# A change to a kernel

A Trainium2 kernel in raw Bass. Each change is traced through the code before it is run; then its result is given, and at the end why.

## The inputs

From the reference program:

~~~python
kernel_name = 'mk_conv_seq_d2_conv_nchw64_dc40f8'
~~~

The reference program's inputs, by name, type and shape:

~~~text
x: float32 [4, 64, 80, 80]
L0_conv_mask: float32 [1, 1, 80, 80]
L1_conv_mask: float32 [1, 1, 80, 80]
~~~

## The kernel

This version passes the check below. Parts that the changes do not touch are left out, as marked.

~~~python
from contextlib import ExitStack
import concourse.bass as bass
from concourse import mybir
F32 = mybir.dt.float32
F16 = mybir.dt.float16
ALU = mybir.AluOpType
ACT = mybir.ActivationFunctionType
AX = mybir.AxisListType
LAYERS, IMAGES, C, SIDE = 2, 4, 64, 80
UNITS = LAYERS * IMAGES
HALF = SIDE // 2
STRIPS, TILES = 3, 14
PITCH = HALF + 1
TW = STRIPS * PITCH
FROWS = TILES + 2
FLEN = FROWS * TW + 4
WRAP = 2 * PITCH
GLEN = TW + TILES * TW + WRAP
PAIRS = TILES // 2
P_CHUNKS = [(0, 4), (4, 4), (8, 3), (11, 3)]
S_CHUNKS = [(0, 3), (3, 4), (7, 3), (10, 4)]
NK = len(P_CHUNKS)
SLOTS = NK * PAIRS
NB = NK * TILES
SHIFT_PARTS = [(0, 112), (112, TW - 1)]
STRIP_PARTS = [(0, 80), (80, WRAP)]
BIG = 1.0e30
FREE = 2
SFREE = 4
LSE_FIRST = 4
MASK_AT, MASK_SUM = 8000, 10000
EXP_AND_LN = 6
FIRST = 2
BODY = range(FIRST, FIRST + SLOTS)
LEAD = 4
AHEAD = 2
def score_list(s):
    if s < 16:
        return [s - FIRST]
    if s < 21:
        return [14, 15] if s == 16 else [s - 1]
    if s < SLOTS:
        return [20, 21] if s == 21 else [s]
    return []
def tile_blocks(j, par):
    k, t = j // PAIRS, 2 * (j % PAIRS) + par
    s0, w = S_CHUNKS[k]
    return w, w if t < s0 else max(0, t // 2 * 2 - s0) if t < s0 + w else 0
def contextual_attention(nc, x, mask0, mask1, ident, valid, out):
    mid = nc.dram_tensor("mid", (IMAGES, C, SIDE, SIDE), F32, kind="Internal").ap()
    with ExitStack() as ctx:
        def sb(name, shape, dt):
            return ctx.enter_context(nc.sbuf_tensor(name, shape, dt))
        def ps(name, shape):
            return ctx.enter_context(nc.psum_tensor(name, shape, F32))
        def sem(name):
            return ctx.enter_context(nc.semaphore(name))
        G = sb("G", [TW, TILES * GLEN], F32)
        HL = sb("HL", [128, FLEN], F16)
        LH = sb("LH", [128, FLEN], F16)
        H1 = sb("H1", [128, FLEN], F16)
        HV = sb("HV", [128, FLEN], F16)
        XP = sb("XP", [128, TILES * STRIPS, 2 * PITCH], F32)
        B = sb("B", [TW, TILES * 2 * 128], F32)
        SQ = sb("SQ", [128, FLEN], F32)
        HS = SQ[64:128, 0:FLEN // 2].bitcast(F16)
        LS = SQ[64:128, FLEN // 2:FLEN].bitcast(F16)
        RB = sb("RB", [TW, TILES * TW], F32)
        SH = sb("SH", [TW, SFREE, 4 * TW], F32)
        SHJ = sb("SHJ", [TW, 4 * TW], F32)
        Z = sb("Z", [TW, 2 * FREE, 4 * TW], F32)
        S = sb("S", [TW, 2 * FREE, 4 * TW], F32)
        OSB = sb("OSB", [128, 4 * STRIPS, 2 * PITCH], F32)
        idn = sb("idn", [128, 128], F32)
        band = sb("band", [TW, TW], F32)
        ones = sb("ones", [64, 1], F32)
        vld = sb("vld", [TW, TILES], F32)
# ... lines 78 to 80 left out
        mmc = sb("mmc", [TW, LAYERS, TILES], F32)
# ... lines 82 to 89 left out
        R = sb("R", [TW, TILES], F32)
        RA = sb("RA", [TW, UNITS * TILES], F32)
# ... lines 92 to 95 left out
        df = sb("df", [TW, NK * TILES], F32)
        ed = sb("ed", [TW, NK * TILES], F32)
# ... lines 98 to 103 left out
        psM = ps("psM", [128, 512])
# ... lines 105 to 107 left out
        mask_in = sem("mask_in")
        mask_step = sem("mask_step")
        mask_cols = sem("mask_cols")
        mask_ready = sem("mask_ready")
        feat_in = sem("feat_in")
        image_in = sem("image_in")
        h_inner = sem("h_inner")
        h_made = sem("h_made")
        l_inner = sem("l_inner")
        l_made = sem("l_made")
        f_in = sem("f_in")
        sq_made = sem("sq_made")
        r_step = sem("r_step")
# ... lines 121 to 132 left out
        s_read = sem("s_read")
        act_gate = sem("act_gate")
        dve_gate = sem("dve_gate")
        pe_gate = sem("pe_gate")
        pool_gate = sem("pool_gate")
# ... lines 138 to 140 left out
        lse_rows = sem("lse_rows")
        wrap_made = sem("wrap_made")
        arg_made = sem("arg_made")
        y_made = sem("y_made")
        sh_in = [sem(f"sh_in{i}") for i in range(SFREE)]
        shj_in = sem("shj_in")
        y1_made = sem("y1_made")
        z_made = sem("z_made")
        z_used = sem("z_used")
        o_read = sem("o_read")
        stored = sem("stored")
        R_STEPS = 10
        LSE_STEPS = 12
        SQ_STEPS = 3
        CLEARED = 8
        N_F = 8
        ROW_BANK = [psB[0:TW, 1, :], psB[0:TW, 1, :], psM[0:TW, :], psB[0:TW, 0, :]]
        def p_cols(k, wrap=False):
            s0, n = P_CHUNKS[k]
            return (s0 + 1) * TW, n * TW + (WRAP if wrap and k == NK - 1 else 0)
        def arg_tiles(i):
            return [(2 * i + TILES - 1) % TILES, 2 * i]
        def place(u, v, s):
            unit = u if s < SLOTS else v
            return None if unit is None else (unit, s % SLOTS // PAIRS, s % PAIRS)
        def out_parts(k):
            s0, n = P_CHUNKS[k]
            for j in range(STRIPS):
                q = [TILES * j + s for s in range(s0, s0 + n + (k == NK - 1)) if s > 0 or j == 0]
                for a in range(2):
                    rows = [r for r in q if 1 - a <= r <= HALF - a]
                    if rows:
                        yield a, j, rows[0] - TILES * j - s0, len(rows), rows[0] - 1 + a
        N_OUT = [len(list(out_parts(k))) for k in range(NK)]
        block = ctx.enter_context(nc.Block())
        @block.sync
        def _(sp):
            def load_rows(src, a, done):
                rows = src.rearrange("c (h two) w -> two c h w", two=2)[1 - a]
                v = XP[64 * a:64 * a + 64, :, :].rearrange("p (t j) w -> p j t w", j=STRIPS)
                for j in range(STRIPS):
                    lo, hi = max(TILES * j, 1 - a), min(TILES * (j + 1), HALF + 1 - a)
                    h = lo - 1 + a
                    sp.dma_start(v[:, j, lo - TILES * j:hi - TILES * j, 1:1 + SIDE],
                                 rows[:, h:h + hi - lo, :]).then_inc(done, 16)
            def load_features(u, w, src):
                if u is not None:
                    sp.wait_ge(b_made, (u + 1) * PAIRS)
                    sp.sem_inc(sp_gate, 1)
                load_rows(src, 1, feat_in)
            def xp_read(w):
                sp.wait_ge(h_inner, w + 1)
                sp.sem_inc(sp_gate, 1)
                sp.wait_ge(sq_made, (w + 1) * SQ_STEPS)
                sp.sem_inc(sp_gate, 1)
                sp.wait_ge(l_inner, w + 1)
                sp.sem_inc(sp_gate, 1)
            def load_image(u, w, src):
                if w is not None:
                    xp_read(w)
                else:
                    sp.wait_ge(b_made, (u + 1) * PAIRS)
                    sp.sem_inc(sp_gate, 1)
                for a in range(2):
                    load_rows(src, a, image_in)
            def lay_out_features(w):
                n = FLEN
                sp.wait_ge(h_made, 2 * (w + 1))
                sp.sem_inc(sp_gate, 1)
                sp.wait_ge(l_made, 2 * (w + 1))
                for dst, src in ((HL[0:64, :], HS), (HL[64:128, :], LS), (LH[0:64, :], LS), (LH[64:128, :], HS),
                                 (H1[0:64, :], HS), (H1[64:128, 0:n - 1], HS[:, 1:n]),
                                 (HV[0:64, :], HS), (HV[64:128, 0:n - TW], HS[:, TW:n])):
                    sp.dma_start(dst, src).then_inc(f_in, 16)
            def store_chunk(u, k, dst):
                sp.wait_ge(o_read, (u * NK + k + 2) * 2)
                v = OSB[:, :, :].rearrange("p (s j) w -> p j s w", j=STRIPS)
                for a, j, s, n, h in out_parts(k):
                    rows = dst.rearrange("c (h two) w -> two c h w", two=2)[1 - a]
                    sp.dma_start(rows[:, h:h + n, :],
                                 v[64 * a:64 * a + 64, j, s:s + n, 1:1 + SIDE]).then_inc(stored, 16)
            def shift_pair(at):
                u, k, i = at
                c0, n = p_cols(k)
                for j, t in enumerate(arg_tiles(i)):
                    o = k * TILES + 2 * i + j
                    sp.wait_ge(y_made, u * NB + o + 1)
                    sp.wait_ge(y1_made, u * NB + o + 1)
                    for p0, p1 in SHIFT_PARTS:
                        g = t * GLEN + c0
                        sp.dma_start(SH[p0 + 1:p1 + 1, o % SFREE, 1:n], G[p0:p1, g:g + n - 1]).then_inc(sh_in[o % SFREE], 16)
            def shift_strip(at):
                u, k, i = at
                c0, n = p_cols(k, True)
                sp.wait_ge(y1_made, u * NB + k * TILES + 1 + SFREE)
                sp.sem_inc(sp_gate, 1)
                sp.wait_ge(z_made, u * SLOTS + k * PAIRS + 1)
                above = (TILES - 1) * GLEN + c0 - TW
                for p0, p1 in STRIP_PARTS:
                    sp.dma_start(SHJ[PITCH + p0:PITCH + p1, 0:n], G[p0:p1, above:above + n]).then_inc(shj_in, 16)
            def body(u, v, w, feat_src, image_src, dst):
                for s in BODY:
                    if s == 3 and w is not None:
                        load_features(u, w, feat_src)
                    if s == 9 and v is not None:
                        load_image(u, w, image_src)
                    if s == SLOTS and w is not None:
                        sp.wait_ge(g_ready, (v + 1) * NB)
                        sp.sem_inc(sp_gate, 1)
                        lay_out_features(w)
                    at = place(u, v, s + LEAD)
                    if at:
                        shift_pair(at)
                    at = place(u, v, s + 2)
                    if at and at[2] == 0:
                        shift_strip(at)
                    if u is not None:
                        for k in range(NK - 1):
                            if s == PAIRS * (k + 1) + 1:
                                store_chunk(u, k, dst)
                        if s == SLOTS + 1:
                            store_chunk(u, NK - 1, dst)
            def one(tensor, b):
                if isinstance(b, int):
                    return tensor[b]
                return tensor[bass.ds(b, 1)].rearrange("o c h w -> (o c) h w")
            sp.sem_inc(stored, 16)
            sp.wait_ge(xp_cleared, 1)
            load_rows(x[0], 1, feat_in)
            sp.dma_start(idn[:, :], ident).then_inc(const_in, 16)
            sp.dma_start(vld[:, :], valid).then_inc(const_in, 16)
            for layer, m in enumerate((mask0, mask1)):
                sp.dma_start(G[layer:layer + 1, 0:SIDE * SIDE],
                             m.rearrange("o c h w -> (o c) (h w)")).then_inc(mask_in, 16)
            sp.wait_ge(cleared, CLEARED)
            sp.sem_inc(sp_gate, 1)
            lay_out_features(0)
            xp_read(0)
            body(None, 0, 1, one(x, 1), one(x, 0), None)
            with sp.Fori(0, 2) as b:
                body(b, b + 1, b + 2, one(x, b + 2), one(x, b + 1), one(mid, b))
            body(2, 3, 4, one(mid, 0), one(x, 3), one(mid, 2))
            body(3, 4, 5, one(mid, 1), one(mid, 0), one(mid, 3))
            with sp.Fori(0, 2) as b:
                body(b + 4, b + 5, b + 6, one(mid, b + 2), one(mid, b + 1), one(out, b))
            body(6, 7, None, None, one(mid, 3), one(out, 2))
            body(7, None, None, None, None, one(out, 3))
            sp.wait_ge(stored, (UNITS * sum(N_OUT) + 1) * 16)
        @block.tensor
        def _(pe):
            pe.sem_inc(z_used, 2)
            pe.wait_ge(const_in, 32)
            pe.wait_ge(cleared, CLEARED)
            def row_squares(v, w):
                pe.wait_ge(sq_made, (w + 1) * SQ_STEPS)
                pe.sem_inc(pe_gate, 1)
                if v is not None:
                    pe.wait_ge(r_rows, v * 4 + 3)
                for r in range(FROWS):
                    last = pe.matmul(psM[0:TW, r:r + 1], SQ[0:64, r * TW:(r + 1) * TW], ones[:, :],
                                     start=True, stop=True)
                last.then_inc(norm_cols, 1)
            def band_sums(v, w):
                pe.wait_ge(r_step, w * R_STEPS + 3)
                pe.matmul(psM[0:TW, 0:TILES], band[:, :], qv[:, :],
                          start=True, stop=True).then_inc(norm_cols, 1)
            def spread(dst, col, t0, t1):
                for i, t in enumerate(range(t0, t1)):
                    last = pe.transpose(dst[:, i * TW:(i + 1) * TW], col[:, t:t + 1].to_broadcast([TW, TW]),
                                        idn[0:TW, 0:TW])
                return last
            def scale_rows(u, v, g):
                pe.wait_ge(r_step, (v + 1) * R_STEPS)
                if u is not None:
                    pe.sem_inc(pe_gate, 1)
                    if g == 2:
                        pe.wait_ge(b_made, (u + 1) * PAIRS)
                    else:
                        pe.wait_ge(arg_made, u * NB + (3 if g == 3 else NK) * TILES)
                if g == 1:
                    pe.sem_inc(pe_gate, 1)
                    pe.wait_ge(r_rows, v * 4 + 1)
                spread(ROW_BANK[g], R, 4 * g, min(4 * g + 4, TILES)).then_inc(r_psum, 1)
            def lse_row(v, w, k):
                pe.wait_ge(lse_dve, v * LSE_STEPS + (LSE_STEPS // 2 if k == 0 else LSE_STEPS))
                pe.sem_inc(pe_gate, 1)
                if k == 0:
                    pe.wait_ge(r_rows, v * 4 + 4)
                elif k == 1 and w is not None:
                    pe.wait_ge(r_rows, w * 4 + 2)
                else:
                    pe.wait_ge(arg_made, v * NB + (k - 1) * TILES)
                s0, n = P_CHUNKS[k]
                spread(psB[0:TW, k % 2, :], lse, s0, s0 + n).then_inc(lse_rows, 1)
            def block_group(v, w, g):
# ... lines 336 to 344 left out
                for t in (2 * g, 2 * g + 1):
                    for b in range(2):
                        xt = XP[:, t * STRIPS:(t + 1) * STRIPS, :].rearrange("p r w -> p (r w)")[:, b:2 * TW:2]
                        o = (t % 2 * 2 + b) * 128
                        last = pe.transpose(psM[0:TW, o:o + 128], xt, idn[:, :])
                last.then_inc(blk_psum, 1)
            TERMS = [(HL, LH, dy, dx) for dy in range(3) for dx in range(3)]
            TERMS += [(H1, H1, dy, 0) for dy in range(3)]
            TERMS += [(HV, HV, 0, 2), (HL, HL, 2, 2)]
            def score_tile(v, j, par):
# ... lines 355 to 365 left out
                for i, (st, mv, dy, dx) in enumerate(TERMS if n else ()):
                    lo, p = (s0 + stored + dy) * TW + dx, (t + dy) * TW + dx
                    last = pe.matmul(psG[0:TW, par, stored * TW:w * TW], st[:, p:p + TW], mv[:, lo:lo + n],
                                     start=i == 0, stop=i == len(TERMS) - 1)
                last.then_inc(g_ready, 1)
            def paste_tile(at, s, j):
                u, k, i = at
# ... lines 373 to 380 left out
                for b in range(2):
                    o = (2 * t + b) * 128
                    last = pe.matmul(psO[:, b, 0:n], B[:, o:o + 128], Z[:, 2 * (s % 2) + j, 0:n],
                                     start=t == 0, stop=t == TILES - 1)
                if j == 1:
                    last.then_inc(z_used, 1)
            def body(u, v, w):
                for s in BODY:
                    at = place(u, v, s)
                    pairs = score_list(s) if v is not None else []
                    if s == 4 and v is not None:
                        scale_rows(u, v, 2)
                    if s == 18 and v is not None:
                        scale_rows(u, v, 3)
                    if s == 5 and u is not None:
                        lse_row(u, v, 2)
                    if s == 10 and u is not None:
                        lse_row(u, v, 3)
                    if s == FIRST and v is not None:
                        pe.wait_ge(f_in, (v + 1) * N_F * 16)
                        pe.sem_inc(pe_gate, 1)
                    if pairs:
                        score_tile(v, pairs[0], 0)
                    if at:
                        paste_tile(at, s, 0)
                    if pairs:
                        score_tile(v, pairs[0], 1)
                    if len(pairs) == 2:
                        score_tile(v, pairs[1], 0)
                    if at:
                        paste_tile(at, s, 1)
                    if len(pairs) == 2:
                        score_tile(v, pairs[1], 1)
                    if s == 24 and v is not None:
                        lse_row(v, w, 0)
                    if w is not None:
                        if s == 8:
                            row_squares(v, w)
                        if s == 10:
                            band_sums(v, w)
                    if v is not None and 21 <= s <= SLOTS - 1:
                        block_group(v, w, s - 21)
                    if w is not None and s in (25, 26):
                        scale_rows(u, w, s - 25)
                if v is not None:
                    lse_row(v, w, 1)
            pe.wait_ge(mask_step, 6)
            for t in range(TILES):
                last = pe.matmul(psM[0:TW, 2 * t:2 * t + 2], G[0:LAYERS, MASK_AT + t * TW:MASK_AT + (t + 1) * TW],
                                 idn[0:LAYERS, 0:LAYERS], start=True, stop=True)
            last.then_inc(mask_cols, 1)
            pe.wait_ge(mask_ready, 1)
            pe.sem_inc(pe_gate, 1)
            row_squares(None, 0)
            band_sums(None, 0)
            scale_rows(None, 0, 0)
            scale_rows(None, 0, 1)
            body(None, 0, 1)
            with pe.Fori(0, UNITS - 2) as u:
                body(u, u + 1, u + 2)
            body(UNITS - 2, UNITS - 1, None)
            body(UNITS - 1, None, None)
        @block.scalar
        def _(act):
            act.add_instruction(mybir.InstLoadActFuncSet(name=nc.get_next_instruction_name(), engine=act.engine,
                                                         act_func_set_id=EXP_AND_LN))
            act.sem_inc(even_read, 1)
# ... lines 448 to 450 left out
            def high_features(v, w):
                act.wait_ge(feat_in, (w + 1) * STRIPS * 16)
                if v is not None:
                    act.sem_inc(act_gate, 1)
                    act.wait_ge(f_in, (v + 1) * N_F * 16)
                inner = HS[:, TW:TW * (TILES + 1)].rearrange("p (r w) -> p r w", w=PITCH)[:, :, 1:1 + HALF]
                act.activation(inner, XP[64:128, :, 1:1 + SIDE:2], ACT.Copy).then_inc(h_inner, 1)
                act.wait_ge(h_inner, w + 1)
                act.activation(HS[:, PITCH:TW], HS[:, TILES * TW:TILES * TW + WRAP], ACT.Copy).then_inc(h_made, 1)
                act.activation(HS[:, (TILES + 1) * TW:(TILES + 1) * TW + WRAP], HS[:, TW + PITCH:2 * TW],
                               ACT.Copy).then_inc(h_made, 1)
            def squares(w):
                for at, strip, n in ((TW, 0, TILES * STRIPS), (PITCH, (TILES - 1) * STRIPS, STRIPS - 1),
                                     ((TILES + 1) * TW, 1, STRIPS - 1)):
                    act.activation(SQ[0:64, at:at + n * PITCH].rearrange("p (r w) -> p r w", w=PITCH)[:, :, 1:1 + HALF],
                                   XP[64:128, strip:strip + n, 1:1 + SIDE:2], ACT.Square).then_inc(sq_made, 1)
            def roots(w):
                act.wait_ge(r_step, w * R_STEPS + 4)
                act.activation(lnn[:, :], nsq[:, :], ACT.Ln).then_inc(root_made, 1)
                act.wait_ge(root_made, 2 * w + 1)
                act.activation(root[:, :], lnn[:, :], ACT.Exp, scale=0.5).then_inc(root_made, 1)
            def scale_rows(v, g):
                act.wait_ge(r_psum, v * 4 + g + 1)
                n = min(4, TILES - 4 * g) * TW
                act.activation(RB[:, 4 * g * TW:4 * g * TW + n], ROW_BANK[g][:, 0:n], ACT.Copy).then_inc(r_rows, 1)
            def block_group(u, v, g):
                if u is not None:
                    act.wait_ge(z_used, u * SLOTS + (NK - 1) * PAIRS + g + 1 + 2)
                    act.sem_inc(act_gate, 1)
                act.wait_ge(blk_psum, v * PAIRS + g + 1)
                act.activation(B[:, g * 512:(g + 1) * 512], psM[0:TW, :], ACT.Copy).then_inc(b_made, 1)
            def columns_free(u, j, par):
                k, i = j // PAIRS, j % PAIRS
                if u is not None:
                    if k == 0:
                        act.wait_ge(wrap_made, u * PAIRS + min(i + 2, PAIRS))
                        act.sem_inc(act_gate, 1)
                    act.wait_ge(z_made, u * SLOTS + k * PAIRS + min(i + par + 1, PAIRS) + 1)
                    act.sem_inc(act_gate, 1)
            def copy_scores(u, v, j, par):
                k, t = j // PAIRS, 2 * (j % PAIRS) + par
                s0, w = S_CHUNKS[k]
                columns_free(u, j, par)
                act.wait_ge(g_ready, v * NB + 2 * j + par + 1)
                c = t * GLEN + (s0 + 1) * TW
                act.activation(G[:, c:c + w * TW], psG[0:TW, par, 0:w * TW],
                               ACT.Copy).then_inc((even_read, odd_read)[par], 1)
            def score_sums(v, j):
# ... lines 499 to 501 left out
                for par in range(FREE):
# ... lines 503 to 507 left out
                    for m, y in enumerate(parts):
                        c = (k + m) * TILES + t
                        last = act.activation(y, y, ACT.Exp, bias=nm[:, k * TILES + t:k * TILES + t + 1],
                                              accum_out=sg[:, c:c + 1])
                    last.then_inc(s_read, 1)
            def softmax_pair(at):
                u, k, i = at
                c0, n = p_cols(k)
                for j, t in enumerate(arg_tiles(i)):
                    act.wait_ge(arg_made, u * NB + k * TILES + 2 * i + j + 1)
                    act.sem_inc(act_gate, 1)
                    y = G[:, t * GLEN + c0:t * GLEN + c0 + n]
                    act.activation(y, y, ACT.Exp, bias=nb[:, bass.ds(u * TILES + t, 1)]).then_inc(y_made, 1)
            def read_out(u, k):
                c = u * NK + k
                n = p_cols(k, True)[1]
                act.wait_ge(stored, (u * sum(N_OUT) + sum(N_OUT[:k]) + 1) * 16)
                act.sem_inc(act_gate, 1)
                act.wait_ge(z_used, u * SLOTS + (k + 1) * PAIRS + 2)
                for b in range(2):
                    act.activation(OSB[:, 0:n // PITCH, b:b + 2 * HALF + 1:2],
                                   psO[:, b, 0:n].rearrange("p (s w) -> p s w", w=PITCH)[:, :, 0:HALF + 1],
                                   ACT.Copy, scale=0.25).then_inc(o_read, 1)
            def lse_tiles(second):
                return slice(LSE_FIRST, TILES) if second else slice(0, LSE_FIRST)
            def by_chunk(a, second):
                return a[:, :].rearrange("p (k t) -> p k t", t=TILES)[:, :, lse_tiles(second)]
            def lse_exp(v, second):
                act.wait_ge(lse_dve, v * LSE_STEPS + (LSE_STEPS // 2 if second else 0) + 2)
                act.activation(by_chunk(ed, second), by_chunk(df, second), ACT.Exp).then_inc(lse_act, 1)
            def lse_log(v, second):
                act.wait_ge(lse_dve, v * LSE_STEPS + (LSE_STEPS // 2 if second else 0) + 4)
                t = lse_tiles(second)
                act.activation(lns[:, t], tot[:, t], ACT.Ln).then_inc(lse_act, 1)
            def body(u, v, w):
                for s in BODY:
                    at = place(u, v, s + LEAD)
                    pairs = score_list(s) if v is not None else []
                    if u is not None and s % PAIRS == 0 and s <= SLOTS:
                        read_out(u, s // PAIRS - 1)
                    for n, j in enumerate(pairs):
                        copy_scores(u, v, j, 0)
                        if at and n == 0 and s != 24:
                            softmax_pair(at)
                        copy_scores(u, v, j, 1)
                        if s == 23:
                            lse_exp(v, False)
                        if s == 24:
                            lse_log(v, False)
                        if j:
                            score_sums(v, j - 1)
                    if s == SLOTS and v is not None:
                        score_sums(v, SLOTS - 1)
                    if at and not pairs:
                        softmax_pair(at)
                    if s == SLOTS and v is not None:
                        lse_exp(v, True)
                    if s == SLOTS + 1 and v is not None:
                        lse_log(v, True)
                    if s == 24 and at:
                        softmax_pair(at)
                    if s == 4 and v is not None:
                        scale_rows(v, 2)
                    if s == 18 and v is not None:
                        scale_rows(v, 3)
                    if w is not None:
                        if s == 5:
                            high_features(v, w)
                        if s == 6:
                            squares(w)
                        if s == 12:
                            roots(w)
                        if s in (25, 26):
                            scale_rows(w, s - 25)
                    if v is not None and (NK - 1) * PAIRS <= s < SLOTS:
                        g = s - (NK - 1) * PAIRS
                        block_group(u, v, g)
            act.wait_ge(cleared, CLEARED)
            high_features(None, 0)
            squares(0)
            roots(0)
            scale_rows(0, 0)
            scale_rows(0, 1)
            act.wait_ge(mask_ready, 1)
            act.sem_inc(act_gate, 1)
            body(None, 0, 1)
            with act.Fori(0, UNITS - 2) as u:
                body(u, u + 1, u + 2)
            body(UNITS - 2, UNITS - 1, None)
            body(UNITS - 1, None, None)
        @block.vector
        def _(dve):
            for tile, value in ((HL[:, :].bitcast(F32), 0.0), (LH[:, :].bitcast(F32), 0.0), (H1[:, :].bitcast(F32), 0.0),
                                (HV[:, :].bitcast(F32), 0.0), (ones[:, :], 1.0), (SH[:, :, :], 0.0), (SHJ[:, :], 0.0)):
                dve.memset(tile, value).then_inc(cleared, 1)
            dve.sem_inc(z_made, 1)
            dve.sem_inc(y1_made, SFREE)
            def low_features(w):
                dve.wait_ge(h_inner, w + 1)
                inner = lambda a: a[:, TW:TW * (TILES + 1)].rearrange("p (r w) -> p r w", w=PITCH)[:, :, 1:1 + HALF]
                dve.tensor_tensor(inner(LS), XP[64:128, :, 1:1 + SIDE:2], inner(HS), ALU.subtract).then_inc(l_inner, 1)
                dve.wait_ge(l_inner, w + 1)
                dve.tensor_copy(LS[:, PITCH:TW], LS[:, TILES * TW:TILES * TW + WRAP]).then_inc(l_made, 1)
                dve.tensor_copy(LS[:, (TILES + 1) * TW:(TILES + 1) * TW + WRAP], LS[:, TW + PITCH:2 * TW]).then_inc(l_made, 1)
            def column_sums(w):
                dve.wait_ge(norm_cols, w * 2 + 1)
                dve.tensor_copy(qs[:, :], psM[0:TW, 0:FROWS]).then_inc(r_step, 1)
                dve.wait_ge(r_step, w * R_STEPS + 1)
                dve.tensor_tensor(qv[:, :], qs[:, 0:TILES], qs[:, 1:TILES + 1], ALU.add).then_inc(r_step, 1)
                dve.wait_ge(r_step, w * R_STEPS + 2)
                dve.tensor_tensor(qv[:, :], qv[:, :], qs[:, 2:TILES + 2], ALU.add).then_inc(r_step, 1)
            def squared_norms(w):
                dve.wait_ge(norm_cols, w * 2 + 2)
                dve.tensor_scalar(nsq[:, :], psM[0:TW, 0:TILES], 1e-8, None, ALU.max).then_inc(r_step, 1)
            def scales(v, w):
                at = w * R_STEPS
                dve.wait_ge(root_made, 2 * (w + 1))
                dve.reciprocal(rcp[:, :], root[:, :]).then_inc(r_step, 1)
                dve.wait_ge(r_step, at + 5)
                dve.tensor_tensor(quo[:, :], nsq[:, :], rcp[:, :], ALU.mult).then_inc(r_step, 1)
                dve.wait_ge(r_step, at + 6)
                dve.tensor_tensor(nrm2[:, :], quo[:, :], root[:, :], ALU.add).then_inc(r_step, 1)
                dve.wait_ge(r_step, at + 7)
                dve.reciprocal(rcp[:, :], nrm2[:, :]).then_inc(r_step, 1)
                dve.wait_ge(r_step, at + 8)
                if v is not None:
                    dve.sem_inc(dve_gate, 1)
                    dve.wait_ge(r_rows, (v + 1) * 4)
                mm = mm20[:, bass.ds(w * TILES, TILES)]
                dve.tensor_tensor(R[:, :], rcp[:, :], mm, ALU.mult).then_inc(r_step, 1)
                dve.tensor_tensor(RA[:, bass.ds(w * TILES, TILES)], rcp[:, :], mm, ALU.mult).then_inc(r_step, 1)
            def score_pair(v, j):
# ... lines 640 to 642 left out
                if i == 0 and k != 1:
                    dve.wait_ge(r_rows, v * 4 + max(k + 1, 2))
                    dve.sem_inc(dve_gate, 1)
                slot = 2 * (j % 2)
                for par, read in enumerate((even_read, odd_read)):
                    c = (2 * i + par) * GLEN + (s0 + 1) * TW
                    dve.wait_ge(s_read, v * NB + 2 * j + par + 1)
# ... lines 650 to 652 left out
                    dve.tensor_tensor_reduce(S[:, slot + par, 0:n], G[:, c:c + n], RB[:, s0 * TW:s0 * TW + n], 1.0, 0.0,
                                             ALU.mult, ALU.max, mx[:, slot + par:slot + par + 1]).then_inc(max_made, 1)
                dve.wait_ge(max_made, v * NB + 2 * j + 2)
                c = k * TILES + 2 * i
                dve.tensor_scalar(nm[:, c:c + 2], mx[:, slot:slot + 2], -1.0, None, ALU.mult).then_inc(neg_made, 1)
            def lse_tiles(second):
                return slice(LSE_FIRST, TILES) if second else slice(0, LSE_FIRST)
            def by_tile(a, second):
                return a[:, 0:NK * TILES].rearrange("p (k t) -> p t k", t=TILES)[:, lse_tiles(second), :]
            def by_chunk(a, second):
                return a[:, 0:NK * TILES].rearrange("p (k t) -> p k t", t=TILES)[:, :, lse_tiles(second)]
            def lse_max(v, second):
                at, t = v * LSE_STEPS + (LSE_STEPS // 2 if second else 0), lse_tiles(second)
                dve.wait_ge(neg_made, v * SLOTS + (NK - 1) * PAIRS + t.stop // 2)
                dve.tensor_reduce(nM[:, t], by_tile(nm, second), AX.X, ALU.min).then_inc(lse_dve, 1)
                dve.wait_ge(lse_dve, at + 1)
                dve.tensor_tensor(by_chunk(df, second), nM[:, t].unsqueeze(1).to_broadcast([TW, NK, t.stop - t.start]),
                                  by_chunk(nm, second), ALU.subtract).then_inc(lse_dve, 1)
            def lse_sum(v, second):
# ... lines 672 to 675 left out
                dve.tensor_tensor(own, own, sg[:, NK * TILES + t.start:NK * TILES + t.stop],
                                  ALU.add).then_inc(own_made, 1)
                dve.wait_ge(own_made, v * 2 + second + 1)
                dve.sem_inc(dve_gate, 1)
# ... lines 680 to 682 left out
                dve.wait_ge(lse_dve, at + 3)
                dve.tensor_reduce(tot[:, t], by_tile(df, second), AX.X, ALU.add).then_inc(lse_dve, 1)
            def lse_columns(v, second):
                at, t = v * LSE_STEPS + (LSE_STEPS // 2 if second else 0), lse_tiles(second)
                dve.wait_ge(lse_act, v * 4 + 2 * second + 2)
                dve.tensor_tensor(tot[:, t], lns[:, t], nM[:, t], ALU.subtract).then_inc(lse_dve, 1)
                dve.wait_ge(lse_dve, at + 5)
                dve.tensor_tensor(lse[:, t], tot[:, t], big[:, t], ALU.max).then_inc(lse_dve, 1)
            def argument_pair(at):
                u, k, i = at
                c0, n = p_cols(k)
                if i == 0:
                    dve.wait_ge(lse_rows, u * NK + k + 1)
                    dve.sem_inc(dve_gate, 1)
                for t in arg_tiles(i):
                    g = G[:, t * GLEN + c0:t * GLEN + c0 + n]
                    dve.scalar_tensor_tensor(out=g, in0=g, scalar=RA[:, bass.ds(u * TILES + t, 1)],
                                             in1=psB[0:TW, k % 2, 0:n],
                                             op0=ALU.mult, op1=ALU.subtract).then_inc(arg_made, 1)
            def add_shifted(at):
                u, k, i = at
                c0, n = p_cols(k)
                for j, t in enumerate(arg_tiles(i)):
                    o = k * TILES + 2 * i + j
                    dve.wait_ge(sh_in[o % SFREE], (u * (NB // SFREE) + o // SFREE + 1) * 16 * len(SHIFT_PARTS))
                    g = G[:, t * GLEN + c0:t * GLEN + c0 + n]
                    dve.tensor_tensor(g, g, SH[:, o % SFREE, 0:n], ALU.add).then_inc(y1_made, 1)
            def sum_pair(at, s):
                u, k, i = at
                c0, n = p_cols(k, True)
                slot = 2 * (s % 2)
                dve.wait_ge(y1_made, u * NB + k * TILES + min(2 * i + 3, TILES) + SFREE)
                dve.sem_inc(dve_gate, 1)
                if k == NK - 1 and i == 0:
                    dve.wait_ge(wrap_made, (u + 1) * PAIRS)
                    dve.sem_inc(dve_gate, 1)
                if i == 0:
                    dve.wait_ge(shj_in, (u * NK + k + 1) * 16 * len(STRIP_PARTS))
                    dve.sem_inc(dve_gate, 1)
                dve.wait_ge(z_used, u * SLOTS + k * PAIRS + i + 1)
                g = G[:, :].rearrange("p (t c) -> p t c", c=GLEN)
                if i == 0:
                    dve.tensor_tensor(Z[:, slot, 0:n], g[:, 0, c0:c0 + n], SHJ[:, 0:n], ALU.add)
                    dve.tensor_tensor(Z[:, slot + 1, 0:n], g[:, 1, c0:c0 + n], g[:, 0, c0 - TW:c0 - TW + n],
                                      ALU.add).then_inc(z_made, 1)
                else:
                    dve.tensor_tensor(Z[:, slot:slot + 2, 0:n], g[:, 2 * i:2 * i + 2, c0:c0 + n],
                                      g[:, 2 * i - 1:2 * i + 1, c0 - TW:c0 - TW + n], ALU.add).then_inc(z_made, 1)
            def body(u, v, w):
                for s in BODY:
                    at = place(u, v, s + LEAD)
                    if at and s != 24:
                        if s == SLOTS + 1:
                            lse_sum(v, True)
                        argument_pair(at)
                    at_y = place(u, v, s + AHEAD)
                    if at_y:
                        add_shifted(at_y)
                    at_z = place(u, v, s + 1)
                    if at_z:
                        sum_pair(at_z, s + 1)
                    if s == 23 and v is not None:
                        lse_max(v, False)
                    if s == 24 and v is not None:
                        lse_columns(v, False)
                    if s == SLOTS and v is not None:
                        lse_max(v, True)
                    if s == SLOTS + 1 and v is not None:
                        lse_columns(v, True)
                    if v is not None:
                        for j in score_list(s):
                            score_pair(v, j)
                    if s == 23 and v is not None:
                        lse_sum(v, False)
                    if s == 24 and at:
                        argument_pair(at)
                    if w is not None:
                        if s == 6:
                            low_features(w)
                        if s == 9:
                            column_sums(w)
                        if s == 11:
                            squared_norms(w)
                        if s == 20:
                            scales(v, w)
            dve.memset(G[0:LAYERS, MASK_AT:MASK_AT + FROWS * TW + 4], 0.0).then_inc(mask_step, 1)
            dve.wait_ge(mask_in, 32)
            dve.sem_inc(dve_gate, 1)
            dve.wait_ge(mask_step, 1)
            m = G[0:LAYERS, 0:SIDE * SIDE].rearrange("p (h w) -> p h w", w=SIDE)
            mf = G[0:LAYERS, MASK_AT:MASK_AT + FROWS * TW + 4]
            ms = G[0:LAYERS, MASK_SUM:MASK_SUM + FROWS * TW]
            f = mf[:, 0:FROWS * TW].rearrange("p (r j w) -> p j r w", j=STRIPS, w=PITCH)
            for j in range(STRIPS):
                lo, hi = max(TILES * j - 1, 0), min(TILES * j + TILES + 1, HALF)
                r = lo - (TILES * j - 1)
                last = dve.tensor_copy(f[:, j, r:r + hi - lo, 1:1 + HALF], m[:, 2 * lo:2 * hi:2, 0:SIDE:2])
            last.then_inc(mask_step, 1)
            wide, tall = FROWS * TW, TILES * TW
            dve.wait_ge(mask_step, 2)
            dve.tensor_tensor(ms[:, :], mf[:, 0:wide], mf[:, 1:wide + 1], ALU.add).then_inc(mask_step, 1)
            dve.wait_ge(mask_step, 3)
            dve.tensor_tensor(ms[:, :], ms[:, :], mf[:, 2:wide + 2], ALU.add).then_inc(mask_step, 1)
            dve.wait_ge(mask_step, 4)
            dve.tensor_tensor(mf[:, 0:tall], ms[:, 0:tall], ms[:, TW:TW + tall], ALU.add).then_inc(mask_step, 1)
            dve.wait_ge(mask_step, 5)
            dve.tensor_tensor(mf[:, 0:tall], mf[:, 0:tall], ms[:, 2 * TW:2 * TW + tall], ALU.add).then_inc(mask_step, 1)
            dve.wait_ge(const_in, 32)
            dve.tensor_tensor(band[:, :], idn[0:TW, 0:TW], idn[0:TW, 1:TW + 1], ALU.add).then_inc(mask_step, 1)
            dve.wait_ge(mask_step, 7)
            dve.tensor_tensor(band[:, :], band[:, :], idn[0:TW, 2:TW + 2], ALU.add).then_inc(mask_step, 1)
            dve.wait_ge(mask_cols, 1)
            dve.tensor_scalar(mmc[:, :, :], psM[0:TW, 0:LAYERS * TILES].rearrange("p (t l) -> p l t", l=LAYERS),
                              0.0, None, ALU.is_equal).then_inc(mask_ready, 1)
            dve.memset(G[:, :].rearrange("p (t c) -> p t c", c=GLEN)[:, :, 0:TW], 0.0)
            dve.wait_ge(mask_ready, 1)
            for layer in range(LAYERS):
                last = dve.tensor_tensor(mmc[:, layer, :], mmc[:, layer, :], vld[:, :], ALU.mult)
            last.then_inc(mask_ready, 1)
            dve.wait_ge(mask_ready, 2)
            for u in range(UNITS):
                at = slice(u * TILES, (u + 1) * TILES)
                dve.tensor_scalar(mm20[:, at], mmc[:, u // IMAGES, :], 20.0, None, ALU.mult).then_inc(mask_ready, 1)
                dve.tensor_scalar(nb[:, at], mmc[:, u // IMAGES, :], -1.0, BIG, ALU.add, ALU.mult).then_inc(mask_ready, 1)
            dve.tensor_scalar(big[:, :], vld[:, :], -2.0 * BIG, BIG, ALU.mult, ALU.add).then_inc(mask_ready, 1)
            dve.wait_ge(mask_ready, 2 + 2 * UNITS + 1)
            dve.sem_inc(dve_gate, 1)
            low_features(0)
            column_sums(0)
            squared_norms(0)
            scales(None, 0)
            body(None, 0, 1)
            with dve.Fori(0, UNITS - 2) as u:
                body(u, u + 1, u + 2)
            body(UNITS - 2, UNITS - 1, None)
            body(UNITS - 1, None, None)
        @block.gpsimd
        def _(pool):
            pool.memset(XP[:, :, :], 0.0).then_inc(xp_cleared, 1)
            pool.memset(SQ[:, :], 0.0).then_inc(cleared, 1)
            pool.wait_ge(cleared, CLEARED)
            pool.sem_inc(pool_gate, 1)
            def wrap(u, i):
                if i == 0 and not (isinstance(u, int) and u == 0):
                    pool.wait_ge(z_made, u * SLOTS + 1)
                    pool.sem_inc(pool_gate, 1)
                pool.wait_ge(y1_made, u * NB + 2 * i + 2 + SFREE)
                pool.sem_inc(pool_gate, 1)
                g = G[:, :].rearrange("p (t c) -> p t c", c=GLEN)
                g = g[:, 0::TILES - 1, :] if i == 0 else g[:, 2 * i - 1:2 * i + 1, :]
                pool.tensor_copy(g[:, :, GLEN - WRAP:GLEN], g[:, :, TW + PITCH:2 * TW]).then_inc(wrap_made, 1)
            def body(u, v):
                for s in BODY:
                    if s < 5 and u is not None:
                        wrap(u, s + 2)
                    if s >= SLOTS and v is not None:
                        wrap(v, 2 * (s - SLOTS))
                        wrap(v, 2 * (s - SLOTS) + 1)
            body(None, 0)
            with pool.Fori(0, UNITS - 1) as u:
                body(u, u + 1)
            body(UNITS - 1, None)
def kernel(x, L0_conv_mask, L1_conv_mask):
# ... lines 846 to 848 left out
    nc = bacc.Bacc("TRN2", target_bir_lowering=False, num_devices=1)
    rows = np.arange(TW) // PITCH * TILES
    valid = (rows[:, None] + np.arange(TILES)[None, :] < HALF) & (np.arange(TW) % PITCH < HALF)[:, None]
    arrays = {
        "x": np.ascontiguousarray(x),
        "mask0": np.ascontiguousarray(L0_conv_mask),
        "mask1": np.ascontiguousarray(L1_conv_mask),
        "ident": np.eye(128, dtype=np.float32),
        "valid": valid.astype(np.float32),
    }
    ins = [nc.dram_tensor(n, a.shape, mybir.dt.from_np(a.dtype), kind="ExternalInput").ap() for n, a in arrays.items()]
    out = nc.dram_tensor("out", (IMAGES, C, SIDE, SIDE), F32, kind="ExternalOutput").ap()
# ... lines 861 to 863 left out
~~~

## The check

Each version is built for the chip and then run in the instruction-level simulator with its race detector on. The run must end, and the outputs must be finite and agree with the reference within bounds. A version can fail by a data race, a semaphore race, a deadlock, NaN or inf, wrong values, a read of memory that it has not written, or a refusal by the build. The simulator fills memory that was never written with NaN and refuses most reads of bytes that still belong to an earlier tile.

## Change 1, to the kernel above

~~~diff
--- before.py
+++ after.py
@@ -28,7 +28,6 @@
 FREE = 2
 SFREE = 4
 LSE_FIRST = 4
-MASK_AT, MASK_SUM = 8000, 10000
 EXP_AND_LN = 6
 FIRST = 2
 BODY = range(FIRST, FIRST + SLOTS)
@@ -153,6 +152,9 @@
         LSE_STEPS = 12
         SQ_STEPS = 3
         CLEARED = 8
+        MROWS = HALF + 1
+        mrow = Z[0:MROWS, 2, 0:LAYERS * SIDE].rearrange("p (l w) -> p l w", w=SIDE)
+        mstrip = Z[0:MROWS, 0:LAYERS, 0:STRIPS * TW]
         N_F = 8
         ROW_BANK = [psB[0:TW, 1, :], psB[0:TW, 1, :], psM[0:TW, :], psB[0:TW, 0, :]]
         def p_cols(k, wrap=False):
@@ -171,6 +173,12 @@
                     rows = [r for r in q if 1 - a <= r <= HALF - a]
                     if rows:
                         yield a, j, rows[0] - TILES * j - s0, len(rows), rows[0] - 1 + a
+        def packs(which):
+            n = FLEN
+            parts = {"HL": ((HL[0:64, :], HS), (HL[64:128, :], LS)), "LH": ((LH[0:64, :], LS), (LH[64:128, :], HS)),
+                     "H1": ((H1[0:64, :], HS), (H1[64:128, 0:n - 1], HS[:, 1:n])),
+                     "HV": ((HV[0:64, :], HS), (HV[64:128, 0:n - TW], HS[:, TW:n]))}
+            return [part for name in which for part in parts[name]]
         N_OUT = [len(list(out_parts(k))) for k in range(NK)]
         block = ctx.enter_context(nc.Block())
         @block.sync
@@ -203,14 +211,11 @@
                     sp.sem_inc(sp_gate, 1)
                 for a in range(2):
                     load_rows(src, a, image_in)
-            def lay_out_features(w):
-                n = FLEN
+            def lay_out_features(w, which):
                 sp.wait_ge(h_made, 2 * (w + 1))
                 sp.sem_inc(sp_gate, 1)
                 sp.wait_ge(l_made, 2 * (w + 1))
-                for dst, src in ((HL[0:64, :], HS), (HL[64:128, :], LS), (LH[0:64, :], LS), (LH[64:128, :], HS),
-                                 (H1[0:64, :], HS), (H1[64:128, 0:n - 1], HS[:, 1:n]),
-                                 (HV[0:64, :], HS), (HV[64:128, 0:n - TW], HS[:, TW:n])):
+                for dst, src in packs(which):
                     sp.dma_start(dst, src).then_inc(f_in, 16)
             def store_chunk(u, k, dst):
                 sp.wait_ge(o_read, (u * NK + k + 2) * 2)
@@ -247,7 +252,7 @@
                     if s == SLOTS and w is not None:
                         sp.wait_ge(g_ready, (v + 1) * NB)
                         sp.sem_inc(sp_gate, 1)
-                        lay_out_features(w)
+                        lay_out_features(w, ("HL", "LH", "H1", "HV"))
                     at = place(u, v, s + LEAD)
                     if at:
                         shift_pair(at)
@@ -267,14 +272,15 @@
             sp.sem_inc(stored, 16)
             sp.wait_ge(xp_cleared, 1)
             load_rows(x[0], 1, feat_in)
+            sp.wait_ge(mask_step, 1)
+            for layer, m in enumerate((mask0, mask1)):
+                sp.dma_start(mrow[1:MROWS, layer, :],
+                             m.rearrange("o c (h two) w -> two (o c h) w", two=2)[0]).then_inc(mask_in, 16)
             sp.dma_start(idn[:, :], ident).then_inc(const_in, 16)
             sp.dma_start(vld[:, :], valid).then_inc(const_in, 16)
-            for layer, m in enumerate((mask0, mask1)):
-                sp.dma_start(G[layer:layer + 1, 0:SIDE * SIDE],
-                             m.rearrange("o c h w -> (o c) (h w)")).then_inc(mask_in, 16)
             sp.wait_ge(cleared, CLEARED)
             sp.sem_inc(sp_gate, 1)
-            lay_out_features(0)
+            lay_out_features(0, ("HL", "H1"))
             xp_read(0)
             body(None, 0, 1, one(x, 1), one(x, 0), None)
             with sp.Fori(0, 2) as b:
@@ -424,11 +430,15 @@
                         scale_rows(u, w, s - 25)
                 if v is not None:
                     lse_row(v, w, 1)
-            pe.wait_ge(mask_step, 6)
-            for t in range(TILES):
-                last = pe.matmul(psM[0:TW, 2 * t:2 * t + 2], G[0:LAYERS, MASK_AT + t * TW:MASK_AT + (t + 1) * TW],
-                                 idn[0:LAYERS, 0:LAYERS], start=True, stop=True)
+            pe.wait_ge(mask_step, 2)
+            for layer in range(LAYERS):
+                for j in range(STRIPS):
+                    last = pe.matmul(psM[0:TW, layer * FROWS:(layer + 1) * FROWS], mstrip[:, layer, j * TW:(j + 1) * TW],
+                                     idn[0:MROWS, TILES * j:TILES * j + FROWS], start=j == 0, stop=j == STRIPS - 1)
             last.then_inc(mask_cols, 1)
+            pe.wait_ge(mask_step, 7)
+            pe.matmul(psM[0:TW, 0:LAYERS * TILES], band[:, :], df[:, 0:LAYERS * TILES],
+                      start=True, stop=True).then_inc(mask_cols, 1)
             pe.wait_ge(mask_ready, 1)
             pe.sem_inc(pe_gate, 1)
             row_squares(None, 0)
@@ -585,6 +595,9 @@
             act.wait_ge(cleared, CLEARED)
             high_features(None, 0)
             squares(0)
+            act.wait_ge(l_made, 2)
+            for dst, src in packs(("LH", "HV")):
+                act.dma_start(dst, src).then_inc(f_in, 16)
             roots(0)
             scale_rows(0, 0)
             scale_rows(0, 1)
@@ -597,6 +610,7 @@
             body(UNITS - 1, None, None)
         @block.vector
         def _(dve):
+            dve.memset(Z[0:MROWS, 0:LAYERS + 1, :], 0.0).then_inc(mask_step, 1)
             for tile, value in ((HL[:, :].bitcast(F32), 0.0), (LH[:, :].bitcast(F32), 0.0), (H1[:, :].bitcast(F32), 0.0),
                                 (HV[:, :].bitcast(F32), 0.0), (ones[:, :], 1.0), (SH[:, :, :], 0.0), (SHJ[:, :], 0.0)):
                 dve.memset(tile, value).then_inc(cleared, 1)
@@ -765,34 +779,28 @@
                             squared_norms(w)
                         if s == 20:
                             scales(v, w)
-            dve.memset(G[0:LAYERS, MASK_AT:MASK_AT + FROWS * TW + 4], 0.0).then_inc(mask_step, 1)
+            dve.wait_ge(mask_step, 1)
+            dve.sem_inc(dve_gate, 1)
             dve.wait_ge(mask_in, 32)
-            dve.sem_inc(dve_gate, 1)
-            dve.wait_ge(mask_step, 1)
-            m = G[0:LAYERS, 0:SIDE * SIDE].rearrange("p (h w) -> p h w", w=SIDE)
-            mf = G[0:LAYERS, MASK_AT:MASK_AT + FROWS * TW + 4]
-            ms = G[0:LAYERS, MASK_SUM:MASK_SUM + FROWS * TW]
-            f = mf[:, 0:FROWS * TW].rearrange("p (r j w) -> p j r w", j=STRIPS, w=PITCH)
             for j in range(STRIPS):
-                lo, hi = max(TILES * j - 1, 0), min(TILES * j + TILES + 1, HALF)
-                r = lo - (TILES * j - 1)
-                last = dve.tensor_copy(f[:, j, r:r + hi - lo, 1:1 + HALF], m[:, 2 * lo:2 * hi:2, 0:SIDE:2])
+                c = j * TW + j * PITCH + 1
+                last = dve.tensor_copy(mstrip[:, :, c:c + HALF], mrow[:, :, 0:SIDE:2])
             last.then_inc(mask_step, 1)
-            wide, tall = FROWS * TW, TILES * TW
-            dve.wait_ge(mask_step, 2)
-            dve.tensor_tensor(ms[:, :], mf[:, 0:wide], mf[:, 1:wide + 1], ALU.add).then_inc(mask_step, 1)
-            dve.wait_ge(mask_step, 3)
-            dve.tensor_tensor(ms[:, :], ms[:, :], mf[:, 2:wide + 2], ALU.add).then_inc(mask_step, 1)
-            dve.wait_ge(mask_step, 4)
-            dve.tensor_tensor(mf[:, 0:tall], ms[:, 0:tall], ms[:, TW:TW + tall], ALU.add).then_inc(mask_step, 1)
-            dve.wait_ge(mask_step, 5)
-            dve.tensor_tensor(mf[:, 0:tall], mf[:, 0:tall], ms[:, 2 * TW:2 * TW + tall], ALU.add).then_inc(mask_step, 1)
             dve.wait_ge(const_in, 32)
             dve.tensor_tensor(band[:, :], idn[0:TW, 0:TW], idn[0:TW, 1:TW + 1], ALU.add).then_inc(mask_step, 1)
-            dve.wait_ge(mask_step, 7)
+            dve.wait_ge(mask_step, 3)
             dve.tensor_tensor(band[:, :], band[:, :], idn[0:TW, 2:TW + 2], ALU.add).then_inc(mask_step, 1)
+            mq = ed[:, 0:LAYERS * FROWS].rearrange("p (l r) -> p l r", r=FROWS)
+            mv = df[:, 0:LAYERS * TILES].rearrange("p (l t) -> p l t", t=TILES)
             dve.wait_ge(mask_cols, 1)
-            dve.tensor_scalar(mmc[:, :, :], psM[0:TW, 0:LAYERS * TILES].rearrange("p (t l) -> p l t", l=LAYERS),
+            dve.tensor_copy(ed[:, 0:LAYERS * FROWS], psM[0:TW, 0:LAYERS * FROWS]).then_inc(mask_step, 1)
+            dve.wait_ge(mask_step, 5)
+            dve.tensor_tensor(mv, mq[:, :, 0:TILES], mq[:, :, 1:TILES + 1], ALU.add).then_inc(mask_step, 1)
+            dve.wait_ge(mask_step, 6)
+            dve.tensor_tensor(mv, mv, mq[:, :, 2:TILES + 2], ALU.add).then_inc(mask_step, 1)
+            low_features(0)
+            dve.wait_ge(mask_cols, 2)
+            dve.tensor_scalar(mmc[:, :, :], psM[0:TW, 0:LAYERS * TILES].rearrange("p (l t) -> p l t", t=TILES),
                               0.0, None, ALU.is_equal).then_inc(mask_ready, 1)
             dve.memset(G[:, :].rearrange("p (t c) -> p t c", c=GLEN)[:, :, 0:TW], 0.0)
             dve.wait_ge(mask_ready, 1)
@@ -807,7 +815,6 @@
             dve.tensor_scalar(big[:, :], vld[:, :], -2.0 * BIG, BIG, ALU.mult, ALU.add).then_inc(mask_ready, 1)
             dve.wait_ge(mask_ready, 2 + 2 * UNITS + 1)
             dve.sem_inc(dve_gate, 1)
-            low_features(0)
             column_sums(0)
             squared_norms(0)
             scales(None, 0)
~~~

### Trace

**Step 1. Hunks in order.**
- The constants `MASK_AT, MASK_SUM` go.
- `MROWS = 41` arrives, with `mrow` (Z slot 2, partitions 0:41, columns 0:160) and `mstrip` (Z slots 0 and 1, columns 0:369).
- `packs(which)` lists the eight feature DMAs by destination: HL, LH, H1, HV.
- `lay_out_features(w, which)` keeps its `h_made` and `l_made` waits. The body call passes all four names.
- The SP prologue waits on `mask_step` 1 and loads the even mask rows into `mrow`. It then loads idn and vld, and lays out only HL and H1.
- PE makes six mask matmuls into psM columns 0:32, then one band matmul into psM columns 0:28. `mask_cols` now reaches 2.
- The ACT prologue gets `act.wait_ge(l_made, 2)` and four DMAs for LH and HV, each incrementing `f_in`.
- DVE adds a Z memset, strip copies, and sums through `ed` and `df`. `low_features(0)` moves earlier.

**Step 2. Mask memory and its first writers.**
TW = 123 and Z is [123, 4, 492]. `dve.memset(Z[0:MROWS, 0:LAYERS + 1, :], 0.0)` writes slots 0 to 2 on 41 partitions and gives `mask_step` 1. SP waits for 1, then DMAs partitions 1..40, 80 columns per layer. DVE waits for `mask_step` 1 and `mask_in` 32, which is both DMAs in full. Row 0 of `mrow` stays zero. The strip copies start at c = 1, 165 and 329. The last ends at 369, inside the slot, and reads slot 2 while writing slots 0 and 1. All bytes have a writer.

**Step 3. Do the six matmuls give the old layout?**
The stationary operand is [41, 123] and the moving operand is `idn[0:41, 14j:14j+16]`. For j = 0 the output at (m, r) is row p = r, for j = 1 it is p = 14 + r, and for j = 2 it is p = 28 + r, with rows above 40 giving zero. Row p holds half row p-1. The removed code placed half row 14j-1+r at r, which is the same. Each strip fills only m = 41j+1..41j+40 and the rest is zero, so the accumulation merges the strips. Layer 1's start matmul clears bits in the bank but not layer 0's finished data, as the Trainium skill's PSUM page states. The layout agrees.

**Step 4. Sums and the band.**
DVE copies 32 columns to `ed` (56 wide) after `mask_cols` 1, giving `mask_step` 5. The adds into `df` give 6 and 7, each behind a wait for its predecessor. The counts are 1 memset, 2 strips, 3 and 4 band, 5 copy, 6 and 7 adds, matching every wait value. The band matmul gives v[m]+v[m+1]+v[m+2]. At m = 121 the missing v[123] is a w = 0 column, hence zero. At m = 122 the remainder is 40, so `valid` is zero. The `(l t)` view matches columns 0:28. No value changes where it counts.

**Step 5. psM and Z reuse.**
The band matmul writes psM after `mask_step` 7, which follows DVE's read at 5. `row_squares` writes psM after `mask_ready` 1, which follows DVE's second read. Z is next written by `sum_pair`, long after DVE waited on `mask_cols` 1, when PE had finished reading it. `df` is next written after `mask_cols` 2. G no longer holds the mask, and its leading columns are still zeroed. All of these close.

**Step 6. Can the prologue lock?**
ACT runs `high_features(None, 0)` and `squares(0)`, then waits on `l_made` 2. That needs DVE's `low_features(0)`, which needs `mask_cols` 1 and `h_inner` 1. `mask_cols` 1 needs const_in, cleared and `mask_step` 2, none of them from ACT after this point. PE's `row_squares` needs `sq_made` 3, already issued by ACT. There is no cycle.

**Step 7. `f_in` count.**
SP issues four DMAs (64) and ACT four (64). PE waits for 1*8*16 = 128, so only the full set satisfies it. Unit 1's layout comes after `g_ready` reaches NB. No partial count can pass, even with two queues.

**Step 8. What orders the ACT DMAs after the bytes they read?**
`packs(("LH", "HV"))` yields LH[0:64] from LS, LH[64:128] from all of HS, HV[0:64] from all of HS, and HV[64:128] from HS[:, TW:n]. HS has three writers in `high_features`: the inner area, incrementing `h_inner`, and two halo copies, `HS[:, PITCH:TW]` and `HS[:, (TILES + 1) * TW:... + WRAP]`, each incrementing `h_made`. The memset is covered by `cleared`.

The only wait between the halo copies and the DMAs is `act.wait_ge(l_made, 2)`. Does `l_made` 2 imply `h_made` 2? Its producer `low_features(0)` waits for `h_inner` 1 and `l_inner` 1. It reads `inner(HS)` and copies the LS halos. It never waits on `h_made`. DVE's earlier waits are on `mask_step`, `mask_in`, `const_in` and `mask_cols`, and PE's `mask_cols` chain contains no ACT increment. So `l_made` covers LS and inner HS, but not the HS halos.

**Step 9. Does standing on the same engine order them?**
The halo activations come earlier in ACT's stream, followed by three squares. The Trainium skill's PSUM page says a sequencer instruction waits only for prior ones to be dispatched, not completed, and its DMA page says any semaphore wait happens on the issuing sequencer before dispatch. A DMA issued from ACT reads HS through the DMA engines, outside ACT's FIFO datapath. The kernel itself waits on `h_inner` between ACT's inner write and ACT's own halo read. ACT never waits on `sq_made` before the DMAs, so the squares prove nothing either. SP's version has `sp.wait_ge(h_made, 2 * (w + 1))`. The ACT path has no counterpart, so the halo write and DMA read are unordered.

**Step 10. Remaining new accesses.**
The LH and HV destinations were cleared by DVE memsets, and ACT waited for `cleared`. Their DMAs touch disjoint halves. An ACT-issued plain fp16 copy is a legal HWDGE transfer. Later overwriting of HS waits for `f_in`. `band` is read by PE after `mask_step` 7. These are in order.

**Step 11. Weighing.**
The mask rewrite holds in values, counts and space. The one fault is the missing `h_made` ordering before ACT's DMAs of LH and HV. In timing the halo copies would probably finish early, so values may well come out right, but nothing orders the accesses and a race detector works from ordering. The forecast is a data race on the HS halo bytes, met in the prologue before any output.

Verdict before the run: it fails with a data race (chance of passing: 10 in 100).

### Result

The version failed with a data race.

~~~text
RaceCondition: Single-core race (core 0)
READ(SQ) without proper synchronization with prior op WRITE(SQ) which is Activation instruction #2, but this READ is only synchronized with Activation instructions through #1. The current op is SDMA packets on HWDGE queue of Activation (qActDynamicHW) engines 0,1,2,3,4,5,6,7,8,9,10,11,12,13,14,15 (#1 on engine 0).
Prior Instruction I-5532 : ACT Activation wait:S[h_inner]>=1 out=[dt.float16@SQ_set+252457:[[3944, 64], [1, 82]]] in=[dt.float16@SQ_set+254138:[[3944, 64], [1, 82]], 0, 1, 0] func=ActivationFunctionType.Copy  update:S[h_made]++1
Current Instruction I-5539 : ACT DMACopy out=[dt.float16@LH_set+126208:[[1972, 64], [1, 1972]]] in=[dt.float16@SQ_set+252416:[[3944, 64], [1, 1972]]] queue=qActDynamicHW mode=Copy oob_is_err=True cce_op=AluOpType.bypass single_packet=False ant_dge_precooked=False  update:S[f_in]+=16
~~~

## Trying a fix

Steps 8 and 9 found this. Activation instruction #2, I-5532, writes the HS halo inside `SQ` and increments `h_made`; I-5539 copies all 1972 columns of HS into `LH`, synchronized only through #1. The repair makes ACT wait for `h_made` 2 before its four DMAs.

~~~diff
--- before.py
+++ after.py
@@ -596,4 +596,6 @@
             high_features(None, 0)
             squares(0)
+            act.wait_ge(h_made, 2)
+            act.sem_inc(act_gate, 1)
             act.wait_ge(l_made, 2)
             for dst, src in packs(("LH", "HV")):
~~~

Both halo copies increment `h_made`, so a count of 2 covers every HS byte that the LH and HV DMAs read; `l_made` 2 still covers LS. ACT has already issued both copies, so the wait adds no cycle, and later `h_made` increments come from ACT itself. The gate increment separates the two waits as elsewhere. `f_in` still totals 128. The remaining risk is a second fault in the mask rewrite or moved `low_features(0)`, which recounting does not show. Chance of passing: 90 in 100.

The patched version passed the check.

The run confirms that the wait on `h_made` 2 closes the reported race and that no second fault shows in the simulator; the patched version was not run on a chip. The patch cures the fault: it orders both halo copies before the four ACT DMAs. Only the three DMAs that read HS need that order; the first, from LS to `LH[0:64, :]`, does not, and the wait holds it back as well. The mask rewrite and the split of the DMAs stay, and SP's `lay_out_features` already has its wait.

## Why change 1 failed

The deciding rule is on the Trainium skill's PSUM page: the sequencer waits for earlier engine instructions to be dispatched, not completed. A DMA that ACT issues therefore needs a wait or an explicit drain for bytes that ACT itself wrote. Before the change, `sp.wait_ge(h_made, 2 * (w + 1))` protected these reads.

A chip would lack the order too. Stale halos there seem unlikely, since the DVE subtraction covers 1680 elements per partition after `h_inner`, but this is inferred and was not run.

The trace in hindsight. The forecast was right. Step 8 decided it by following `l_made` back to `h_inner` and finding no `h_made`; step 9 closed the escape that ACT's own queue might order a DMA behind its activations. Both steps hold. Rechecked numbers include strip starts 1, 165 and 329 with end 369, `mask_step` 7, and the `f_in` total of 128. Step 11's guess that the copies "would probably finish early" is settled by no run. The patched version's pass supports steps 2 to 7 and 10 in the simulator, since it leaves the mask rewrite and the split of the DMAs unchanged.

To carry over. When DMAs are moved to another issuing engine, list every writer of the bytes they read and make sure that a wait on the new engine covers each one, or, for writes by the new issuing engine itself, a wait or an explicit drain. Check that a wait on a downstream semaphore really reaches the last of those writes, here the halo copies and not only the inner one.
